# A change to a kernel

A Trainium2 kernel in raw Bass. Each change is traced through the code before it is run; then its result is given, and at the end why.

## The inputs

From the reference program:

~~~python
kernel_name = 'mk_adaln_d2_jaxref_r8_f3b2fb'
~~~

The reference program's inputs, by name, type and shape:

~~~text
L0_attn_x: float32 [2, 1024, 128]
L0_attn_WQ: float32 [128, 128]
L0_attn_WK: float32 [128, 128]
L0_attn_WV: float32 [128, 128]
L0_attn_WO: float32 [128, 128]
L0_ffn_gate_w: float32 [64, 128]
L0_ffn_gate_bias: float32 [64]
L0_ffn_eg_w: float32 [64, 64, 128]
L0_ffn_eu_w: float32 [64, 64, 128]
L0_ffn_ed_w: float32 [64, 128, 64]
L0_ffn_sg_w: float32 [128, 128]
L0_ffn_su_w: float32 [128, 128]
L0_ffn_sd_w: float32 [128, 128]
L0_c: float32 [2, 128]
L0_wmod: float32 [128, 768]
L1_attn_ln0_w: float32 [128]
L1_attn_ln0_b: float32 [128]
L1_attn_ln1_w: float32 [4, 128]
L1_attn_ln1_b: float32 [4, 128]
L1_attn_ln2_w: float32 [4, 128]
L1_attn_ln2_b: float32 [4, 128]
L1_attn_time_decay: float32 [4, 128]
L1_attn_time_first: float32 [4, 128]
L1_attn_tmk: float32 [4, 128]
L1_attn_tmv: float32 [4, 128]
L1_attn_tmr: float32 [4, 128]
L1_attn_Wk: float32 [4, 128, 128]
L1_attn_Wv: float32 [4, 128, 128]
L1_attn_Wr: float32 [4, 128, 128]
L1_attn_Wo: float32 [4, 128, 128]
L1_attn_cmk: float32 [4, 128]
L1_attn_cmr: float32 [4, 128]
L1_attn_Wck: float32 [4, 512, 128]
L1_attn_Wcv: float32 [4, 128, 512]
L1_attn_Wcr: float32 [4, 128, 128]
L1_ffn_gate_w: float32 [128, 8]
L1_ffn_w1: float32 [8, 128, 64]
L1_ffn_w2: float32 [8, 64, 128]
L1_ffn_w3: float32 [8, 128, 64]
L1_c: float32 [2, 128]
L1_wmod: float32 [128, 768]
~~~

## The kernel

This version passes the check below. Parts that the changes do not touch are left out, as marked.

~~~python
import math
from contextlib import ExitStack
import concourse.bass as bass
from concourse import mybir
ALU = mybir.AluOpType
ACT = mybir.ActivationFunctionType
F32 = mybir.dt.float32
BF16 = mybir.dt.bfloat16
AX_X = mybir.AxisListType.X
P = 128
B = 2
S = 1024
T = B * S
NT = T // P
CH = 512
NC = T // CH
H = 16
DK = P // H
HG = 4
NG = B * H // HG
NEG = -1e30
ROWS = 9 * DK
RING = 4
EXP_LN_SET = 6
VECS = ["ln1_w", "ln1_b", "ln2_w", "ln2_b", "time_decay", "time_first", "tmk", "tmv", "tmr", "cmk", "cmr"]
LN1W, LN1B, LN2W, LN2B, DECAY, FIRST, TMK, TMV, TMR, CMK, CMR = range(11)
LAYERS = 4
class Memory:
    def __init__(self, nc, ctx):
        self.nc, self.ctx = nc, ctx
    def sb(self, name, shape, dt=F32):
        return self.ctx.enter_context(self.nc.sbuf_tensor(name, shape, dt))
    def sem(self, name):
        return self.nc.alloc_semaphore(name)
class LnSems:
    def __init__(self, mem):
        self.centred = mem.sem("ln_centred")
        self.squared = mem.sem("ln_squared")
        self.variance = mem.sem("ln_variance")
        self.logged = mem.sem("ln_logged")
        self.rstd = mem.sem("ln_rstd")
        self.scaled = mem.sem("ln_scaled")
def chunk(c, n=CH):
    return slice(c * n, (c + 1) * n)
def load_act_set(nc, act, set_id):
    act.add_instruction(mybir.InstLoadActFuncSet(name=nc.get_next_instruction_name(), act_func_set_id=set_id,
                                                 engine=mybir.EngineType.Activation, ins=[], outs=[]))
def ln_centre(pe, G, n, src, par=None):
    par = n % 2 if par is None else par
    if not isinstance(n, int) or n >= 2:
        pe.wait_ge(G.ln.scaled, n - 1)
    pe.matmul(G.bank[par][:, :], G.centre[:, :], src, start=True, stop=True).then_inc(G.ln.centred, 1)
def ln_variance(pe, G, n, par=None):
    par = n % 2 if par is None else par
    pe.wait_ge(G.ln.squared, n + 1)
    if not isinstance(n, int) or n >= 2:
        pe.wait_ge(G.ln.rstd, n - 1)
    pe.matmul(G.bank[2 + par][:, :], G.mean[:, :], G.sq[:, par, :], start=True, stop=True)\
        .then_inc(G.ln.variance, 1)
def ln_square(act, G, n, par=None):
    par = n % 2 if par is None else par
    act.wait_ge(G.ln.centred, n + 1)
    if not isinstance(n, int) or n >= 2:
        act.wait_ge(G.ln.variance, n - 1)
    act.activation(G.sq[:, par, :], G.bank[par][:, :], ACT.Square).then_inc(G.ln.squared, 1)
def ln_rstd(act, G, n, par=None):
    par = n % 2 if par is None else par
    act.wait_ge(G.ln.variance, n + 1)
    if not isinstance(n, int) or n >= 2:
        act.wait_ge(G.ln.scaled, n - 1)
    act.activation(G.rs[:, par, :], G.bank[2 + par][:, :], ACT.Ln, bias=G.eps[:, 0:1])\
        .then_inc(G.ln.logged, 1)
    act.wait_ge(G.ln.logged, n + 1)
    act.activation(G.rs[:, par, :], G.rs[:, par, :], ACT.Exp, scale=-0.5).then_inc(G.ln.rstd, 1)
def ln_scale(dve, G, n, dst, w, par=None):
    par = n % 2 if par is None else par
    dve.wait_ge(G.ln.rstd, n + 1)
    dve.scalar_tensor_tensor(dst, G.bank[par][:, :], w, G.rs[:, par, :], ALU.mult, ALU.mult)\
        .then_inc(G.ln.scaled, 1)
class Global:
    pass
def stage_setup(nc, G, A):
    mem = G.mem
    with ExitStack() as ctx:
# ... lines 85 to 104 left out
        with nc.Block() as block:
            @block.sync
            def _(sp):
                for c in range(NC):
                    sp.dma_start(x_tok[:, 4 * c:4 * c + 4, :], x_d[:, 4 * c:4 * c + 4, :]).then_inc(x_in[c], 16)
                for i, name in enumerate(["WQ", "WK", "WV", "WO"]):
                    sp.dma_start(w_nat[:, i, :], A["L0_attn_" + name]).then_inc(w_in, 16)
                sp.dma_start(gate_nat[:, :], A["L0_ffn_gate_w"]).then_inc(w_in, 16)
                sp.dma_start(G.gate1[:, :], A["L1_ffn_gate_w"]).then_inc(vec_in, 16)
                sp.dma_start(G.gate_bias[:, :], A["L0_ffn_gate_bias"].rearrange("(o e) -> o e", o=1)
                             .to_broadcast([P, 64])).then_inc(vec_in, 16)
            @block.scalar
            def _(act):
                for i in range(2):
                    with nc.allow_non_contiguous_dma(reason="two columns of 128"):
                        act.dma_start(c_t[:, i, :], A[f"L{i}_c"].rearrange("b p -> p b")).then_inc(c_in, 16)
                    act.dma_start(wmod[:, i, :, :], A[f"L{i}_wmod"].rearrange("k (j m) -> k j m", j=6))\
                        .then_inc(c_in, 16)
                for v, name in enumerate(VECS):
                    act.dma_start(vec_rows[4 * v:4 * v + 4, :], A["L1_attn_" + name]).then_inc(vec_in, 16)
                for v, name in enumerate(["ln0_w", "ln0_b"]):
                    act.dma_start(vec_rows[44 + v:45 + v, :], A["L1_attn_" + name].rearrange("(o c) -> o c", o=1))\
                        .then_inc(vec_in, 16)
# ... lines 128 to 160 left out
            def _(dve):
# ... lines 162 to 194 left out
                for l in range(2):
                    dve.scalar_tensor_tensor(mag[:, l], gates[:, l], -1.0, gates[:, l], ALU.mult, ALU.max)\
                        .then_inc(mod_step, 1)
                dve.tensor_scalar(ones, ones, 1.0, None, ALU.add).then_inc(mod_step, 1)
                dve.wait_ge(mod_step, 5)
                dve.tensor_scalar(mag[:, :, :, :], mag[:, :, :, :], 0.25, None, ALU.max).then_inc(mod_step, 1)
                dve.wait_ge(mod_step, 6)
                for l in range(2):
# ... lines 203 to 270 left out
                def keep(c):
                    for i in range(2):
                        act.wait_ge(qk_psum, 2 * c + i + 1)
                        if c >= 2:
                            act.wait_ge(parts_out[i][c % 2], (16, 48)[i])
                        act.copy(part[:, i, 0, c % 2, :], G.bank[4 + i][:, :]).then_inc(hi_done, 1)
                    act.wait_ge(v_psum, c + 1)
                    for g in range(4):
                        mm = act.copy(G.va[:, 4 * (c // 2) + g, 4 * (c % 2):4 * (c % 2) + 4, :, 0:DK],
                                      G.bank[6][:, :].rearrange("p (t g h d) -> p g t h d", t=4, g=4, h=4)[:, g])
                    mm.then_inc(v_kept, 1)
# ... lines 282 to 306 left out
                        dve.tensor_tensor(part[:, i, 2, c % 2, :], rest[:, i, c % 2, :], part[:, i, 1, c % 2, :],
                                          ALU.subtract).then_inc(lo_done, 1)
                for c in range(NC):
                    b = c // 2
                    ln_scale(dve, G, c, h[:, chunk(c)], ca[:, b:b + 1])
                    dve.wait_ge(G.ln.scaled, c + 1)
                    dve.tensor_scalar(h[:, chunk(c)], h[:, chunk(c)], sa[:, b:b + 1], None, ALU.add)\
                        .then_inc(h_done, 1)
                    if c >= 1:
                        split(c - 1)
                split(NC - 1)
            @block.sync
            def _(sp):
                def store(c):
                    sp.wait_ge(lo_done, 2 * c + 1)
                    sp.dma_start(G.rows_d[0].rearrange("(a d) h t -> (d h) a t", a=3)[:, :, chunk(c)],
                                 part[:, 0, :, c % 2, :]).then_inc(parts_out[0][c % 2], 16)
                    sp.wait_ge(lo_done, 2 * c + 2)
                    for a in range(3):
                        sp.dma_start(G.rows_d[1].rearrange("(r a d) h t -> a (d h) r t", r=3, a=3)[a][:, :, chunk(c)],
                                     part[:, 1, :, c % 2, :]).then_inc(parts_out[1][c % 2], 16)
                store(0)
                store(1)
                for par in range(2):
                    sp.wait_ge(parts_out[0][par], 16)
                    sp.wait_ge(parts_out[1][par], 48)
                sp.wait_ge(G.ones_done, 1)
                load_group(sp, G, 0)
                store(2)
                store(3)
def load_group(sp, G, g):
    heads, tokens = bass.ds(HG * (g % 4), HG), bass.ds((g // 4) * S, S)
    for r in range(3):
        sp.dma_start(G.qa[3 * DK * r:3 * DK * (r + 1), g % RING, :, :], G.rows_d[0][:, heads, tokens])\
            .then_inc(G.qk_in, 16)
    sp.dma_start(G.ka[0:ROWS, g % RING, :, :], G.rows_d[1][:, heads, tokens]).then_inc(G.qk_in, 16)
def stage_attention(nc, G):
    mem = G.mem
    SCALE = 1.0 / math.sqrt(DK)
    PIECES = [(h, i, k0, min(CH, (i + 1) * P - k0), i if k0 == 0 else 4 + i)
              for h in range(HG) for i in range(8) for k0 in range(0, (i + 1) * P, CH)]
    NP = len(PIECES)
    UNITS = [(c, j, p) for c in range(2) for j in range(4 * c + 4) for p in range(2)]
    NU = len(UNITS)
    NQ = NU // 2
    LEAD = 0.84
    reduce_cost = [nk + CH // 4 for _, _, _, nk, _ in PIECES]
    widths = [CH * (c + 1) - max(CH * c, P * j) for c, j, _ in UNITS]
    total_cost, pieces_cost = sum(4 * n for n in widths), sum(reduce_cost)
    SCHED, at, passed, reduced = [], 0, 0, 0
    for u, n in enumerate(widths):
        slots = []
        for cost in (2 * CH, 2 * n, 2 * n if u % 2 else 2 * n):
            passed += cost if slots or u == 0 else 0
            first = at
            while at < NP and reduced < pieces_cost * passed / (LEAD * total_cost):
                reduced += reduce_cost[at]
                at += 1
            slots.append(range(first, at))
        SCHED.append(slots)
    assert at == NP
    TURN = next(u for u in range(NU) if SCHED[u][0].stop == NP) + 2
    PV_C0 = 9
    DEN_C0, OUT_C0 = PV_C0 + 2, PV_C0 + 5
    TAIL_DEN = 2
    with ExitStack() as ctx:
        m = Memory(nc, ctx)
        qa, ka, qk_in = G.qa, G.ka, G.qk_in
        va_g = [m.sb(f"va_g{i}", [P, 8, HG, 32]) for i in range(2)]
        pt = m.sb("pt", [P, 4, 2, CH])
        part_max = m.sb("part_max", [P, HG, 12])
        top = m.sb("top", [P, HG, 8])
        neg = m.sb("neg", [P, 3, HG, 8], BF16)
        neg_rest = m.sb("neg_rest", [P, 2, HG, 8])
        neg_t = m.sb("neg_t", [3 * HG * 8, P], BF16)
        acc = m.sb("acc", [P, 2, CH])
        rden = m.sb("rden", [P, 2, CH])
        v_in = mem.sem("v_in")
        piece_psum, piece_max = mem.sem("piece_psum"), mem.sem("piece_max")
        max_step = mem.sem("max_step")
        neg_turned, neg_kept = mem.sem("neg_turned"), mem.sem("neg_kept")
        neg_in = mem.sem("neg_in")
        score_psum, prob_done, pv_done = mem.sem("score_psum"), mem.sem("prob_done"), mem.sem("pv_done")
        acc_kept, den_psum = mem.sem("acc_kept"), mem.sem("den_psum")
        den_log, den_inv, out_done = mem.sem("den_log"), mem.sem("den_inv"), mem.sem("out_done")
        score_bank = [G.pair[0], G.pair[1]]
        max_bank = [G.bank[4], G.bank[5]]
        acc_bank, misc = G.bank[6], G.bank[7]
        def groups(eng, body):
            body(0, 0, first=True)
            body(1, 1)
            with eng.Fori(1, NG // 2 - 1) as pair:
                for k in range(2):
                    body(2 * pair + k, k)
            body(NG - 2, 0)
            body(NG - 1, 1, last=True)
        with nc.Block() as block:
            @block.sync
            def _(sp):
                def neg_rows(g):
                    sp.wait_ge(neg_kept, g + 1)
                    for a in range(3):
                        sp.dma_start(qa[ROWS + a:ROWS + a + 1, g % RING, :, :].rearrange("o h (t c) -> o (h t) c", c=P),
                                     neg_t[32 * a:32 * a + 32, :]).then_inc(neg_in, 16)
                for g in (1, 2):
                    sp.wait_ge(qk_in, 64 * g)
                    load_group(sp, G, g)
# ... lines 414 to 420 left out
                with sp.Fori(1, NG - 3) as g:
                    scored = NU * g
                    sp.compute_val(scored)
                    sp.wait_ge(qk_in, 64 * (g + 3))
# ... lines 425 to 430 left out
            def _(pool):
                for g in range(2):
                    pool.tensor_copy(va_g[g][:, :, :, :], G.va[:, g, :, :, :]).then_inc(v_in, 1)
                with pool.Fori(1, NG // 2) as pair:
                    for k in range(2):
                        g = 2 * pair + k
                        pool.wait_ge(pv_done, NQ * (g - 1))
                        pool.tensor_copy(va_g[k][:, :, :, :],
                                         G.va[:, bass.ds(g, 1), :, :, :].rearrange("p o t h r -> p (o t) h r"))\
                            .then_inc(v_in, 1)
            @block.tensor
            def _(pe):
                def pieces(g, which):
                    for n in which:
                        h, i, k0, nk, _ = PIECES[n]
                        if not isinstance(g, int) or NP * g + n >= 2:
                            pe.wait_ge(piece_max, NP * g + n - 1)
                        if n == 0:
                            pe.wait_ge(qk_in, 64 * (g + 1))
                        diagonal = k0 + nk == (i + 1) * P
                        bank = max_bank[n % 2]
                        mm = pe.matmul(bank[:, 0:nk], qa[0:ROWS, g % RING, h, chunk(i, P)],
                                       ka[0:ROWS, g % RING, h, k0:k0 + nk], start=True, stop=True)
                        if diagonal:
                            mm = pe.matmul(bank[:, nk - P:nk], G.identb[:, :], G.mask_qk[:, :], start=False, stop=True,
                                           skip_group_check=True)
                        mm.then_inc(piece_psum, 1)
                def scores(g, u):
                    c, j, p = UNITS[u]
                    q0 = max(CH * c, P * j)
                    n = CH * (c + 1) - q0
                    if u == 0:
                        pe.wait_ge(neg_in, 48 * (g + 1))
                    if u >= 2:
                        pe.wait_ge(prob_done, NU * g + u - 1)
                    for k in range(2):
                        out = score_bank[u % 2][:, k, :]
                        diagonal = j >= 4 * c
                        mm = pe.matmul(out[:, 0:n], ka[0:ROWS + 3, g % RING, 2 * p + k, chunk(j, P)],
                                       qa[0:ROWS + 3, g % RING, 2 * p + k, q0:q0 + n], start=True, stop=True)
                        if diagonal:
                            mm = pe.matmul(out[:, 0:P], G.identb[:, :], G.mask_kq[:, :], start=False, stop=True,
                                           skip_group_check=True)
                    mm.then_inc(score_psum, 1)
                def outputs(g, k, q):
                    c, j, _ = UNITS[2 * q]
                    q0 = max(CH * c, P * j)
                    n = CH * (c + 1) - q0
                    pe.wait_ge(prob_done, NU * g + 2 * q + 2)
                    if q == 0:
                        pe.wait_ge(v_in, g + 1)
                    if j == 0 and (not isinstance(g, int) or 2 * g + c):
                        pe.wait_ge(acc_kept, 2 * g + c)
                    for h in range(HG):
                        mm = pe.matmul(acc_bank[32 * h:32 * h + 32, q0 - CH * c:CH], va_g[k][:, j, h, :],
                                       pt[:, 2 * (q % 2) + h // 2, h % 2, 0:n], start=(j == 0),
                                       stop=(j >= 4 * c), skip_group_check=True)
                    mm.then_inc(pv_done, 1)
                def denominators(g, c):
                    pe.wait_ge(acc_kept, 2 * g + c + 1)
                    if not isinstance(g, int) or 2 * g + c:
                        pe.wait_ge(den_log, 2 * g + c)
                    pe.matmul(misc[:, :], G.den_row[:, :], acc[:, c, :], start=True, stop=True).then_inc(den_psum, 1)
                def turn_neg(g):
                    pe.wait_ge(max_step, 6 * (g + 1))
                    pe.transpose(misc[:, :].bitcast(BF16)[0:3 * HG * 8, 0:P], neg[:, :, :, :].rearrange("p a h t -> p (a h t)"),
                                 G.identb[:, :]).then_inc(neg_turned, 1)
                def group(g, k, first=False, last=False):
                    for u in range(NU):
                        if not last:
                            pieces(g + 1, SCHED[u][0])
                            if u == TURN:
                                pe.wait_ge(den_log, 2 * g + 1)
                                turn_neg(g + 1)
                        scores(g, u)
                        if not last:
                            pieces(g + 1, SCHED[u][1])
                        if u % 2 and u >= 3:
                            outputs(g, k, (u - 3) // 2)
                        if not last:
                            pieces(g + 1, SCHED[u][2])
                        if u == DEN_C0:
                            denominators(g, 0)
                        if u == TAIL_DEN and not first:
                            pe.wait_ge(neg_kept, g + 1)
                            denominators(g - 1, 1)
                    outputs(g, k, NQ - 1)
                pieces(0, range(NP))
                turn_neg(0)
                pe.wait_ge(neg_kept, 1)
                groups(pe, group)
                denominators(NG - 1, 1)
            @block.scalar
            def _(act):
                def probabilities(g, u):
                    c, j, p = UNITS[u]
                    n = CH * (c + 1) - max(CH * c, P * j)
                    act.wait_ge(score_psum, NU * g + u + 1)
                    if not isinstance(g, int) or g or u >= 4:
                        act.wait_ge(pv_done, NQ * g + max(0, u // 2 - 1))
                    act.activation(pt[:, u % 4, :, 0:n], score_bank[u % 2][:, :, 0:n], ACT.Exp, scale=SCALE)\
                        .then_inc(prob_done, 1)
                def inverse(g, c):
                    act.wait_ge(den_psum, 2 * g + c + 1)
                    if not isinstance(g, int) or g:
                        act.wait_ge(out_done, 2 * g)
                    act.activation(rden[:, c, :], misc[:, :], ACT.Ln).then_inc(den_log, 1)
                    act.wait_ge(den_log, 2 * g + c + 1)
                    act.activation(rden[:, c, :], rden[:, c, :], ACT.Exp, scale=-1.0).then_inc(den_inv, 1)
                def group(g, k, first=False, last=False):
                    for u in range(NU):
                        probabilities(g, u)
                        if u == DEN_C0 + 1:
                            inverse(g, 0)
                        if u == TAIL_DEN + 1 and not first:
                            inverse(g - 1, 1)
                groups(act, group)
                inverse(NG - 1, 1)
            @block.vector
            def _(dve):
                def pieces(g, which):
                    for n in which:
                        h, i, k0, nk, slot = PIECES[n]
                        dve.wait_ge(piece_psum, NP * g + n + 1)
                        dve.tensor_reduce(part_max[:, h, slot:slot + 1], max_bank[n % 2][:, 0:nk], AX_X, ALU.max)\
                            .then_inc(piece_max, 1)
                def negate(g):
                    dve.wait_ge(piece_max, NP * (g + 1))
                    dve.tensor_tensor(part_max[:, :, 4:8], part_max[:, :, 4:8], part_max[:, :, 8:12], ALU.max)\
                        .then_inc(max_step, 1)
                    dve.wait_ge(max_step, 6 * g + 1)
# ... lines 562 to 572 left out
                def keep_neg(g):
                    dve.wait_ge(neg_turned, g + 1)
                    if not isinstance(g, int) or g:
                        dve.wait_ge(neg_in, 48 * g)
                    dve.tensor_copy(neg_t[:, :], misc[:, :].bitcast(BF16)[0:3 * HG * 8, 0:P]).then_inc(neg_kept, 1)
                def keep_acc(g, c):
                    dve.wait_ge(pv_done, NQ * g + (4, NQ)[c])
                    dve.tensor_copy(acc[:, c, :], acc_bank[:, :]).then_inc(acc_kept, 1)
                def normalise(g, c):
                    dve.wait_ge(den_inv, 2 * g + c + 1)
                    dve.tensor_tensor(G.o[:, g % 4, bass.ds((g // 4) * S + c * CH, CH)], acc[:, c, :], rden[:, c, :],
                                      ALU.mult).then_inc(out_done, 1)
                def group(g, k, first=False, last=False):
                    for u in range(NU):
                        if not last:
                            for which in SCHED[u]:
                                pieces(g + 1, which)
                            if u == TURN:
                                negate(g + 1)
                                keep_neg(g + 1)
                        if u == PV_C0 + 1:
                            keep_acc(g, 0)
                        if u == OUT_C0:
                            normalise(g, 0)
                        if u == 0 and not first:
                            keep_acc(g - 1, 1)
                        if u == TAIL_DEN + 2 and not first:
                            normalise(g - 1, 1)
                pieces(0, range(NP))
                negate(0)
                keep_neg(0)
# ... lines 604 to 606 left out
BIG = 3e38
def stage_router(nc, G):
    mem = G.mem
    E, GROUPS, KEEP_GROUPS, TOP = 64, 8, 4, 6
    PER = E // GROUPS
    with ExitStack() as ctx:
# ... lines 613 to 635 left out
        with nc.Block() as block:
            @block.tensor
            def _(pe):
                def project(c):
                    if c >= 1:
                        pe.wait_ge(x_new, c)
                    for g in range(4):
                        mm = pe.matmul(G.bank[4][:, :], G.wo_t[:, g, :], G.o[:, g, chunk(c)], start=(g == 0), stop=(g == 3))
                    mm.then_inc(wo_psum, 1)
                def logits(c):
                    pe.wait_ge(h_done, c + 1)
                    if c >= 1:
                        pe.wait_ge(exp_done, c)
                    for t in range(4):
                        mm = pe.matmul(G.bank[5][:, chunk(t, E)], G.h[:, chunk(4 * c + t, P)], G.gate0[:, :],
                                       start=True, stop=True)
                    mm.then_inc(logit_psum, 1)
                def turn(c):
                    pe.wait_ge(comb_done, c + 1)
                    if c >= 1:
                        pe.wait_ge(comb_split, 5 * c)
                    for t in range(4):
                        mm = pe.transpose(G.bank[6][0:E, chunk(t, P)], chosen[:, 4 * c + t, :], G.ident[:, :])
                    mm.then_inc(comb_psum, 1)
# ... lines 660 to 671 left out
            def _(act):
                for c in range(NC):
                    ln_square(act, G, n0 + c)
                    ln_rstd(act, G, n0 + c)
                    act.wait_ge(logit_psum, c + 1)
                    act.activation(score[:, 4 * c:4 * c + 4, :],
                                   G.bank[5][:, 0:4 * E].rearrange("p (t e) -> p t e", t=4), ACT.Exp, scale=-1.0)\
                        .then_inc(exp_done, 1)
            @block.vector
            def _(dve):
                count = [0]
                def link(ins):
                    count[0] += 1
                    ins.then_inc(step, 1)
                    dve.wait_ge(step, count[0])
                def residual(c):
                    dve.wait_ge(wo_psum, c + 1)
                    dve.scalar_tensor_tensor(G.x[:, chunk(c)], G.bank[4][:, :], ga[:, c // 2:c // 2 + 1],
                                             G.x[:, chunk(c)], ALU.mult, ALU.add).then_inc(x_new, 1)
                def route(c):
# ... lines 692 to 696 left out
                    link(dve.tensor_tensor(sc, sc, G.gate_bias[:, :].unsqueeze(1).to_broadcast([P, 4, E]), ALU.add))
                    link(dve.tensor_reduce(gmax[:, t4, 0:GROUPS], sc.rearrange("p t (g e) -> p t g e", g=GROUPS), AX_X, ALU.max))
                    for t in range(4 * c, 4 * c + 4):
                        last = dve.max(best[:, t, :], gmax[:, t, 0:GROUPS])
                    link(last)
                    link(dve.tensor_copy(pick[:, t4, 0:KEEP_GROUPS], best[:, t4, 0:KEEP_GROUPS]))
# ... lines 703 to 711 left out
                    for t in range(4 * c, 4 * c + 4):
                        last = dve.max(best6[:, t, :], wide[:, t, 0:E])
                    link(last)
                    link(dve.tensor_copy(pick6[:, t4, 0:TOP], best6[:, t4, 0:TOP]))
# ... lines 716 to 756 left out
            def _(sp):
                for c in range(NC):
                    sp.wait_ge(comb_split, 5 * c + 5)
                    sp.dma_start(G.comb_d[:, :, chunk(c)], part[:, c % 2, :, :]).then_inc(comb_out[c % 2], 16)
                for k in range(2):
                    sp.wait_ge(comb_out[k], 16 * NC // 2)
def stage_experts(nc, G, A):
    mem = G.mem
    STEPS = 33
    with ExitStack() as ctx:
# ... lines 767 to 782 left out
        def steps(eng, body):
            body(0, 0)
            with eng.Fori(0, (STEPS - 3) // 2) as i:
                body(2 * i + 1, 1)
                body(2 * i + 2, 0)
            body(STEPS - 2, 1)
            body(STEPS - 1, 0, last=True)
        def before(s, c):
            return not isinstance(s, int) or 4 * s + c >= 1
        with nc.Block() as block:
            @block.sync
            def _(sp):
                def weights(s, k):
                    e = 2 * (s - 1)
                    for j, name in enumerate(("eg_w", "eu_w")):
                        sp.dma_start(raw[k][:, j, :], A["L0_ffn_" + name].rearrange("e i h -> (e i) h")
                                     [bass.ds(64 * e, P), :]).then_inc(raw_in[k], 16)
                    sp.dma_start(raw[k][:, 2, :].rearrange("h (e i) -> h e i", e=2),
                                 A["L0_ffn_ed_w"][bass.ds(e, 2), :, :].rearrange("e h i -> h e i")).then_inc(raw_in[k], 16)
                def factors(s, k):
                    sp.dma_start(comb6[k][:, :], G.comb_d.rearrange("e a n -> (e a) n")[bass.ds(6 * (s - 1), 6), :])\
                        .then_inc(comb_in[k], 16)
                for j, name in enumerate(("sg_w", "su_w", "sd_w")):
                    sp.dma_start(raw[0][:, j, :], A["L0_ffn_" + name]).then_inc(raw_in[0], 16)
                weights(1, 1)
# ... lines 808 to 819 left out
            def _(pool):
                pool.memset(sel6[:, :], 1.0).then_inc(sel_done, 1)
                pool.memset(one[:, :], 1.0).then_inc(sel_done, 1)
                pool.wait_ge(sel_done, 2)
                pool.affine_select(out=sel6[:, 0:64], in_=sel6[:, 0:64], compare_op=ALU.is_ge, fill=0.0, base=2,
                                   pattern=[[0, 64]], channel_multiplier=-1).then_inc(sel_done, 1)
                pool.affine_select(out=sel6[:, 64:P], in_=sel6[:, 64:P], compare_op=ALU.is_ge, fill=0.0, base=-3,
                                   pattern=[[0, 64]], channel_multiplier=1).then_inc(sel_done, 1)
            @block.tensor
            def _(pe):
                def turn(s, k):
                    pe.wait_ge(raw_in[k], 48 * (s // 2 + 1))
                    pe.wait_ge(w_kept, s)
                    for j in range(3):
                        mm = pe.transpose(t_bank[:, chunk(j, P)], raw[k][:, j, :], G.ident[:, :])
                    mm.then_inc(w_turned, 1)
                def down(s, c, k, first, last):
                    pe.wait_ge(hid_done, 4 * s + c + 1)
                    pe.matmul(y_bank[c][:, :], wt[k][:, 2, :], hid[:, c, :], start=first, stop=last,
                              skip_group_check=True).then_inc(y_psum, 1)
                def step(s, k, last=False):
                    for c in range(NC):
# ... lines 842 to 845 left out
                        pe.matmul(g_bank[:, :], wt[k][:, 0, :], G.h[:, chunk(c)], start=True, stop=True).then_inc(g_psum, 1)
                        if c == 1 and not last:
                            turn(s + 1, 1 - k)
                        if c >= 2:
                            down(s, c - 2, k, isinstance(s, int) and s == 0, last)
                        elif not isinstance(s, int) or s >= 1:
                            down(s - 1, c + 2, 1 - k, isinstance(s, int) and s == 1, False)
                        if before(s, c):
                            pe.wait_ge(gu_done, 4 * s + c)
                        pe.matmul(u_bank[:, :], wt[k][:, 1, :], G.h[:, chunk(c)], start=True, stop=True).then_inc(u_psum, 1)
                        if before(s, c):
                            pe.wait_ge(hid_done, 4 * s + c)
                        if isinstance(s, int) and s == 0:
                            pe.matmul(c_bank[:, :], one[:, 0:P], one[:, :], start=True, stop=True).then_inc(c_psum, 1)
                        else:
                            if c == 0:
                                pe.wait_ge(comb_in[k], 16 * ((s + 1) // 2))
# ... lines 863 to 876 left out
            def _(act):
                def keep_weights(s, k):
                    act.wait_ge(w_turned, s + 1)
                    if not isinstance(s, int) or s >= 2:
                        act.wait_ge(y_psum, 4 * (s - 1))
                    act.copy(wt[k][:, :, :], t_bank[:, 0:3 * P].rearrange("p (j m) -> p j m", j=3)).then_inc(w_kept, 1)
                def step(s, k, last=False):
                    for c in range(NC):
                        act.wait_ge(g_psum, 4 * s + c + 1)
                        if not isinstance(s, int) or 4 * s + c >= 2:
                            act.wait_ge(gu_done, 4 * s + c - 1)
                        act.activation(sg[:, c % 2, :], g_bank[:, :], ACT.Silu).then_inc(silu_done, 1)
                        if c == 1 and not last:
                            keep_weights(s + 1, 1 - k)
                keep_weights(0, 0)
# ... lines 892 to 894 left out
            def _(dve):
                def step(s, k, last=False):
                    for c in range(NC):
                        n = 4 * s + c
                        dve.wait_ge(silu_done, n + 1)
                        dve.wait_ge(u_psum, n + 1)
                        dve.tensor_tensor(gu[:, c % 2, :], sg[:, c % 2, :], u_bank[:, :], ALU.mult).then_inc(gu_done, 1)
                        dve.wait_ge(gu_done, n + 1)
                        dve.wait_ge(c_psum, n + 1)
                        if not isinstance(s, int) or n >= 4:
                            dve.wait_ge(y_psum, n - 3)
                        dve.tensor_tensor(hid[:, c, :], gu[:, c % 2, :], c_bank[:, :], ALU.mult).then_inc(hid_done, 1)
# ... lines 907 to 911 left out
def stage_rwkv_in(nc, G):
    mem = G.mem
    with ExitStack() as ctx:
# ... lines 915 to 921 left out
        CALLS = [(0, 0), (0, 1), (0, 2), (1, 0), (0, 3), (1, 1), (1, 2), (1, 3)]
        with nc.Block() as block:
            @block.tensor
            def _(pe):
                for n, (which, c) in enumerate(CALLS):
                    if which == 1:
                        pe.wait_ge(h_done, c + 1)
                    ln_centre(pe, G, n0 + n, (h if which else G.x)[:, chunk(c)])
                    if n >= 1:
                        ln_variance(pe, G, n0 + n - 1)
                ln_variance(pe, G, n0 + 7)
            @block.scalar
            def _(act):
                for n in range(len(CALLS)):
                    ln_square(act, G, n0 + n)
                    if n >= 1:
                        ln_rstd(act, G, n0 + n - 1)
                ln_rstd(act, G, n0 + 7)
            @block.vector
            def _(dve):
                for n, (which, c) in enumerate(CALLS):
                    bb = c // 2
                    if which == 0:
                        ln_scale(dve, G, n0 + n, h[:, chunk(c)], ca[:, bb:bb + 1])
                        dve.wait_ge(G.ln.scaled, n0 + n + 1)
                        dve.tensor_scalar(h[:, chunk(c)], h[:, chunk(c)], sa[:, bb:bb + 1], None, ALU.add).then_inc(h_done, 1)
                    else:
                        ln_scale(dve, G, n0 + n, G.r[:, chunk(c)], w)
                        dve.wait_ge(G.ln.scaled, n0 + n + 1)
                        dve.tensor_scalar(G.r[:, chunk(c)], G.r[:, chunk(c)], b, None, ALU.add).then_inc(G.r_done, 1)
def stage_rwkv(nc, G, A):
    mem = G.mem
    WK, WV, WR, WO, WCR, WCK, WCV = 0, 1, 2, 3, 4, 5, 9
    NB = 13
    STEPS = 13
    with ExitStack() as ctx:
# ... lines 958 to 986 left out
        def seq(b, q):
            return slice(b * S + q * CH, b * S + (q + 1) * CH)
        with nc.Block() as block:
            @block.sync
            def _(sp):
                with sp.Fori(0, LAYERS) as l:
                    sp.wait_ge(w_turned, 4 * l)
                    one = bass.ds(l, 1)
                    for i, name in enumerate(("Wk", "Wv", "Wr", "Wo", "Wcr")):
                        sp.dma_start(raw[:, i, :], A["L1_attn_" + name][one].rearrange("o a c -> (o a) c"))\
                            .then_inc(w_in, 16)
                    sp.dma_start(raw[:, WCK:WCK + 4, :],
                                 A["L1_attn_Wck"][one].rearrange("o (j f) c -> f (o j) c", f=P)).then_inc(w_in, 16)
                    sp.dma_start(raw[:, WCV:WCV + 4, :].rearrange("p j f -> p (j f)"),
                                 A["L1_attn_Wcv"][one].rearrange("o c f -> (o c) f")).then_inc(w_in, 16)
            @block.tensor
            def _(pe):
                def turn(l):
                    pe.wait_ge(w_in, 112 * (l + 1))
                    pe.wait_ge(relu_done, 16 * l)
                    pe.wait_ge(r_new, 4 * l)
                    for i in range(NB):
                        mm = pe.transpose(G.bank[4 + i // 4][:, chunk(i % 4, P)], raw[:, i, :], G.ident[:, :])
                        if i % 4 == 3 or i == NB - 1:
                            mm.then_inc(w_turned, 1)
                def time_mix(l, b):
# ... lines 1013 to 1019 left out
                    for q in range(2):
                        ch = 4 * l + 2 * b + q
                        pe.wait_ge(mix1, ch + 1)
                        if b == 0 and q == 0:
                            pe.wait_ge(w_kept, 4 * (l + 1))
                        pe.wait_ge(k_kept, ch)
# ... lines 1026 to 1031 left out
                def output(l, b):
                    for q in range(2):
                        pe.wait_ge(wd, STEPS * (2 * l + b + 1))
                        if b == 0:
                            pe.wait_ge((k_kept, v_kept)[q], 4 * l + 4)
                        else:
                            pe.wait_ge(relu_done, 8 * (2 * l + 1))
                        pe.matmul(G.bank[4 + q][:, :], wt[:, WO, :], rw[:, chunk(q)], start=True, stop=True)\
# ... lines 1040 to 1048 left out
                def channel_mix(l, b):
                    u = 2 * l + b
                    def up(q, j):
                        if 4 * q + j >= 2:
                            pe.wait_ge(relu_done, 8 * u + 4 * q + j - 1)
                        pe.matmul(G.bank[4 + j % 2][:, :], wt[:, WCK + j, :], mix[:, 0, q, :], start=True, stop=True)\
                            .then_inc(f_psum, 1)
                    def down(q, j):
                        pe.wait_ge(kf_done, 8 * u + 4 * q + j + 1)
                        if j == 0:
                            if b == 0:
                                pe.wait_ge(sr_done, 2 * l + 2)
                            else:
                                pe.wait_ge(r_new, 4 * l + 2)
                        mm = pe.matmul(G.bank[6 + q][:, :], wt[:, WCV + j, :], kf[:, j, q, :], start=(j == 0), stop=(j == 3))
                        if j == 3:
                            mm.then_inc(kv_psum, 1)
# ... lines 1066 to 1104 left out
                def decays(u):
                    act.wait_ge(wd, STEPS * u + 2)
                    act.activation(e1b[:, :], e1b[:, :], ACT.Exp).then_inc(wa, 1)
                    act.wait_ge(wp, 3 * u + 1)
                    act.activation(e2b[:, :], e2b[:, :], ACT.Exp).then_inc(wa, 1)
                def weights(u):
                    act.wait_ge(wd, STEPS * u + 4)
                    act.activation(e1[:, :], e1[:, :], ACT.Exp).then_inc(wa, 1)
                    act.wait_ge(wd, STEPS * u + 5)
                    act.activation(e2[:, :], e2[:, :], ACT.Exp).then_inc(wa, 1)
                def inverse(u):
                    act.wait_ge(wd, STEPS * u + 11)
                    act.activation(e1[:, :], e1[:, :], ACT.Ln).then_inc(wa, 1)
                    act.wait_ge(wa, 6 * u + 5)
                    act.activation(e1[:, :], e1[:, :], ACT.Exp, scale=-1.0).then_inc(wa, 1)
                def relus(u, q):
                    for j in range(4):
                        f = 8 * u + 4 * q + j
                        act.wait_ge(f_psum, f + 1)
                        if 4 * q + j >= 2:
                            act.wait_ge(kf_done, f - 1)
                        else:
                            act.wait_ge(kf_done, 8 * u)
                        act.activation(rl[:, j % 2, :], G.bank[4 + j % 2][:, :], ACT.Relu).then_inc(relu_done, 1)
                def gate(u):
                    act.wait_ge(cr_psum, u + 1)
                    act.activation(sc[:, :, :], pair[:, 2:4, :], ACT.Sigmoid).then_inc(sc_done, 1)
                    load_act_set(nc, act, EXP_LN_SET)
                def norm2(l, b):
                    n = n0 + 8 * l + 4 + 2 * b
                    for q in range(2):
                        ln_square(act, G, n + q, q)
                    for q in range(2):
                        ln_rstd(act, G, n + q, q)
# ... lines 1139 to 1161 left out
                def recurrence(l, b):
                    u = 2 * l + b
                    pool.wait_ge(wd, STEPS * u + 1)
                    pool.tensor_tensor(e2b[:, :], k_s[:, b, :], pp[:, 1:S + 1], ALU.subtract).then_inc(wp, 1)
                    pool.wait_ge(wa, 6 * u + 4)
                    pool.tensor_tensor(n2[:, :], e2[:, :], v_s[:, b, :], ALU.mult).then_inc(wp, 1)
                    pool.wait_ge(wd, STEPS * u + 9)
                    pool.tensor_tensor(e1[:, :], e1[:, :], bb[:, 0:S], ALU.mult).then_inc(wp, 1)
                def squares(u, q):
                    for j in range(4):
                        f = 8 * u + 4 * q + j
                        pool.wait_ge(relu_done, f + 1)
                        if q == 0 and j == 0:
                            pool.wait_ge(kv_psum, 2 * u)
                        pool.tensor_tensor(kf[:, j, q, :], rl[:, j % 2, :], rl[:, j % 2, :], ALU.mult).then_inc(kf_done, 1)
# ... lines 1177 to 1191 left out
            def _(dve):
                def normed(l, b, q, n, w, bias, hs):
                    ln_scale(dve, G, n, hp[:, b, 1 + q * CH:1 + (q + 1) * CH], vv[:, w:w + 1], q)
                    dve.wait_ge(G.ln.scaled, n + 1)
                    h = hp[:, b, 1 + q * CH:1 + (q + 1) * CH]
                    dve.tensor_scalar(h, h, vv[:, bias:bias + 1], None, ALU.add).then_inc(h_step, 1)
                    dve.wait_ge(h_step, hs + 1)
                    before = hp[:, b, q * CH:(q + 1) * CH]
                    dve.tensor_tensor(diff[:, q, :], h, before, ALU.subtract).then_inc(h_step, 1)
                    dve.wait_ge(h_step, hs + 2)
                    return before
                def time_mix(l, b):
                    for q in range(2):
                        ch = 4 * l + 2 * b + q
                        before = normed(l, b, q, n0 + 8 * l + 2 * b + q, LN1W, LN1B, 16 * l + 4 * b + 2 * q)
                        if b == 0:
                            dve.wait_ge(kv_psum, 4 * l)
                        else:
                            dve.wait_ge(r_psum, ch - 1)
                        for i, tm in enumerate((TMK, TMV, TMR)):
                            last = dve.scalar_tensor_tensor(mix[:, i, q, :], diff[:, q, :], vv[:, tm:tm + 1], before,
                                                            ALU.mult, ALU.add)
                        last.then_inc(mix1, 1)
                def recurrence(l, b):
# ... lines 1216 to 1219 left out
                    dve.wait_ge(k_kept, 4 * l + 2 * b + 2)
                    dve.tensor_tensor_scan(nxt, w.to_broadcast([P, S]), k, -1e38, ALU.add, ALU.max).then_inc(wd, 1)
                    dve.wait_ge(wd, at + 1)
                    dve.scalar_tensor_tensor(e1b[:, :], prev, w, nxt, ALU.add, ALU.subtract).then_inc(wd, 1)
                    dve.scalar_tensor_tensor(qq[:, :], k, first, prev, ALU.add, ALU.max).then_inc(wd, 1)
                    dve.wait_ge(wd, at + 3)
                    dve.tensor_tensor(e1[:, :], prev, qq[:, :], ALU.subtract).then_inc(wd, 1)
                    dve.scalar_tensor_tensor(e2[:, :], k, first, qq[:, :], ALU.add, ALU.subtract).then_inc(wd, 1)
                    dve.wait_ge(v_kept, 4 * l + 2 * b + 2)
                    dve.wait_ge(wa, 6 * u + 2)
                    dve.tensor_tensor(d1[:, :], e2b[:, :], v, ALU.mult).then_inc(wd, 1)
                    dve.wait_ge(wd, at + 6)
                    dve.tensor_tensor_scan(aa[:, 1:S + 1], e1b[:, :], d1[:, :], 0.0, ALU.mult, ALU.add).then_inc(wd, 1)
                    dve.tensor_tensor_scan(bb[:, 1:S + 1], e1b[:, :], e2b[:, :], 0.0, ALU.mult, ALU.add).then_inc(wd, 1)
                    dve.wait_ge(wd, at + 7)
                    dve.wait_ge(wa, 6 * u + 3)
                    dve.tensor_tensor(qq[:, :], e1[:, :], aa[:, 0:S], ALU.mult).then_inc(wd, 1)
                    dve.wait_ge(wp, 3 * u + 2)
                    dve.wait_ge(wd, at + 9)
                    dve.tensor_tensor(qq[:, :], qq[:, :], n2[:, :], ALU.add).then_inc(wd, 1)
                    dve.wait_ge(wp, 3 * u + 3)
                    dve.tensor_tensor(e1[:, :], e1[:, :], e2[:, :], ALU.add).then_inc(wd, 1)
                    dve.wait_ge(wd, at + 10)
                    dve.wait_ge(sr_done, u + 1)
                    dve.tensor_tensor(qq[:, :], qq[:, :], sr[:, b, :], ALU.mult).then_inc(wd, 1)
                    dve.wait_ge(wd, at + 12)
                    dve.wait_ge(wa, 6 * u + 6)
                    dve.tensor_tensor(rw[:, :], qq[:, :], e1[:, :], ALU.mult).then_inc(wd, 1)
# ... lines 1248 to 1264 left out
                def gated(l, b):
                    u = 2 * l + b
                    dve.wait_ge(sc_done, u + 1)
                    for q in range(2):
                        dve.wait_ge(kv_psum, 2 * u + q + 1)
                        dve.tensor_tensor(kvs[:, q, :], sc[:, q, :], G.bank[6 + q][:, :], ALU.mult).then_inc(kv_step, 1)
                        dve.wait_ge(kv_step, 2 * u + q + 1)
                        dve.tensor_tensor(G.r[:, seq(b, q)], G.r[:, seq(b, q)], kvs[:, q, :], ALU.add).then_inc(r_new, 1)
# ... lines 1273 to 1277 left out
                with dve.Fori(0, LAYERS) as l:
# ... lines 1279 to 1282 left out
                    for i in range(2, 4):
                        dve.wait_ge(w_turned, 4 * l + i + 1)
                        dve.tensor_copy(wt[:, 4 * i:4 * i + (4 if i == 2 else 1), :].rearrange("p j m -> p (j m)"),
                                        G.bank[4 + i][:, 0:(4 if i == 2 else 1) * P]).then_inc(w_kept, 1)
                    dve.wait_ge(vec_done, 2 * l + 2)
                    time_mix(l, 0)
# ... lines 1289 to 1295 left out
def stage_last(nc, G, A, out):
    mem = G.mem
    E, TOP = 8, 2
    PAIRS = E // 2
    with ExitStack() as ctx:
# ... lines 1301 to 1325 left out
        NN = PAIRS * NC
# ... lines 1327 to 1329 left out
            def _(sp):
                for dst, name in ((w1, "w1"), (w3, "w3")):
                    sp.dma_start(dst[:, :, :], A["L1_ffn_" + name].rearrange("e d h -> d e h")).then_inc(w_in, 16)
                sp.dma_start(w2[:, :, :], A["L1_ffn_w2"].rearrange("(p e) h d -> (e h) p d", e=2)).then_inc(w_in, 16)
                sp.wait_ge(split_done, 5)
                sp.dma_start(G.comb1_d[:, :, :], part[:, :, :]).then_inc(comb_out, 16)
                sp.wait_ge(comb_out, 16)
                sp.dma_start(comb6[:, :, :], G.comb1_d.rearrange("(p e) a n -> (e a) p n", e=2)).then_inc(comb_in, 16)
                for c in range(NC):
                    sp.wait_ge(o_kept, c + 1)
                    sp.dma_start(out_d[:, 4 * c:4 * c + 4, :], o_tok[:, 4 * c:4 * c + 4, :]).then_inc(o_out, 16)
                sp.wait_ge(o_out, 16 * NC)
            @block.gpsimd
            def _(pool):
                pool.memset(sel6[:, :], 1.0).then_inc(sel_done, 1)
                pool.wait_ge(sel_done, 1)
                pool.affine_select(out=sel6[:, 0:64], in_=sel6[:, 0:64], compare_op=ALU.is_ge, fill=0.0, base=2,
                                   pattern=[[0, 64]], channel_multiplier=-1).then_inc(sel_done, 1)
                pool.affine_select(out=sel6[:, 64:P], in_=sel6[:, 64:P], compare_op=ALU.is_ge, fill=0.0, base=-3,
                                   pattern=[[0, 64]], channel_multiplier=1).then_inc(sel_done, 1)
            @block.tensor
            def _(pe):
                def logits(c):
                    pe.wait_ge(h_done, c + 1)
                    for t in range(4 * c, 4 * c + 4):
                        mm = pe.matmul(G.bank[4][:, chunk(t, E)], G.h[:, chunk(t, P)], G.gate1[:, :], start=True, stop=True)
                    mm.then_inc(logit_psum, 1)
                def down(n):
                    c = n % NC
                    pe.wait_ge(hid_done, n + 1)
                    pe.matmul(G.bank[c][:, :], w2[:, n // NC, :], hid[:, n % 2, :], start=(n < NC), stop=(n >= NN - NC),
                              skip_group_check=True).then_inc(y_psum, 1)
# ... lines 1362 to 1404 left out
                def silu(n):
                    act.wait_ge(gs_done, n + 1)
                    act.activation(sg[:, n % 2, :], gs[:, n % 2, :], ACT.Silu).then_inc(silu_done, 1)
# ... lines 1408 to 1418 left out
                def link(ins):
                    count[0] += 1
                    ins.then_inc(step, 1)
                    dve.wait_ge(step, count[0])
# ... lines 1423 to 1463 left out
                def join(n):
                    dve.wait_ge(silu_done, n + 1)
                    dve.wait_ge(us_done, n + 1)
                    if n >= 2:
                        dve.wait_ge(y_psum, n - 1)
                    dve.tensor_tensor(hid[:, n % 2, :], sg[:, n % 2, :], us[:, n % 2, :], ALU.mult).then_inc(hid_done, 1)
# ... lines 1470 to 1486 left out
def dump(nc, G, out, buf):
    s = G.mem.sem("dumped")
    with nc.Block() as block:
        @block.sync
        def _(sp):
            sp.dma_start(out.rearrange("b s c -> (b s c)").rearrange("(p n) -> p n", p=P), buf).then_inc(s, 16)
            sp.wait_ge(s, 16)
def build(nc, A, out, stop=99):
    G = Global()
    with ExitStack() as ctx:
        mem = G.mem = Memory(nc, ctx)
        psum = ctx.enter_context(nc.psum_tensor("psum", [P, 8, CH], F32))
# ... lines 1499 to 1523 left out
        G.comb_d = nc.dram_tensor("comb_parts", [64, 3, T], BF16).ap()
        G.psum3 = psum
        G.comb1_d = nc.dram_tensor("comb1_parts", [8, 3, T], BF16).ap()
        G.rows_d = [nc.dram_tensor("rows_q", [3 * DK, H, T], BF16).ap(),
                    nc.dram_tensor("rows_k", [ROWS, H, T], BF16).ap()]
# ... lines 1529 to 1562 left out
_INS = ['L0_attn_x', 'L0_attn_WQ', 'L0_attn_WK', 'L0_attn_WV', 'L0_attn_WO', 'L0_ffn_gate_w', 'L0_ffn_gate_bias',
# ... lines 1564 to 1568 left out
def kernel(**inputs):
    import numpy as _np
    import concourse.bacc as _bacc
    from concourse.bass_utils import run_bass_kernel_spmd as _run
    nc = _bacc.Bacc("TRN2", target_bir_lowering=False, num_devices=1)
    arrays, aps = {}, {}
    for name in _INS:
        arrays["in_" + name] = _np.ascontiguousarray(inputs[name])
        aps[name] = nc.dram_tensor("in_" + name, arrays["in_" + name].shape, F32, kind="ExternalInput").ap()
    out = nc.dram_tensor("out_x", (B, S, P), F32, kind="ExternalOutput").ap()
    build(nc, aps, out)
    return _run(nc, [arrays], core_ids=[0]).results[0]["out_x"]
~~~

## The check

Each version is built for the chip and then run in the instruction-level simulator with its race detector on. The run must end, and the outputs must be finite and agree with the reference within bounds. A version can fail by a data race, a semaphore race, a deadlock, NaN or inf, wrong values, a read of memory that it has not written, or a refusal by the build. The simulator fills memory that was never written with NaN and refuses most reads of bytes that still belong to an earlier tile.

## Change 1, to the kernel above

~~~diff
--- before.py
+++ after.py
@@ -349,23 +349,14 @@
     UNITS = [(c, j, p) for c in range(2) for j in range(4 * c + 4) for p in range(2)]
     NU = len(UNITS)
     NQ = NU // 2
-    LEAD = 0.84
-    reduce_cost = [nk + CH // 4 for _, _, _, nk, _ in PIECES]
-    widths = [CH * (c + 1) - max(CH * c, P * j) for c, j, _ in UNITS]
-    total_cost, pieces_cost = sum(4 * n for n in widths), sum(reduce_cost)
-    SCHED, at, passed, reduced = [], 0, 0, 0
-    for u, n in enumerate(widths):
-        slots = []
-        for cost in (2 * CH, 2 * n, 2 * n if u % 2 else 2 * n):
-            passed += cost if slots or u == 0 else 0
-            first = at
-            while at < NP and reduced < pieces_cost * passed / (LEAD * total_cost):
-                reduced += reduce_cost[at]
-                at += 1
-            slots.append(range(first, at))
-        SCHED.append(slots)
+    SCHED, at = [], 0
+    for u in range(NU):
+        front = range(at, min(NP, at + (6 if u == 0 else 1)))
+        back = range(front.stop, min(NP, front.stop + 1))
+        SCHED.append((front, back))
+        at = back.stop
     assert at == NP
-    TURN = next(u for u in range(NU) if SCHED[u][0].stop == NP) + 2
+    TURN = next(u for u in range(NU) if SCHED[u][0].stop == NP) + 1
     PV_C0 = 9
     DEN_C0, OUT_C0 = PV_C0 + 2, PV_C0 + 5
     TAIL_DEN = 2
@@ -507,8 +498,6 @@
                             pieces(g + 1, SCHED[u][1])
                         if u % 2 and u >= 3:
                             outputs(g, k, (u - 3) // 2)
-                        if not last:
-                            pieces(g + 1, SCHED[u][2])
                         if u == DEN_C0:
                             denominators(g, 0)
                         if u == TAIL_DEN and not first:
~~~

### Trace

1. Diff hunks.
 - Hunk 1 replaces the cost-driven `SCHED` of three slots per unit by two slots, `(front, back)`. It drops `LEAD`, `reduce_cost`, `widths`, `total_cost`, `pieces_cost`. `TURN` becomes the first unit whose front stops at `NP`, plus 1. Touched through it: `max_bank` (banks 4 and 5), `misc` (bank 7), `piece_psum`, `piece_max`, `max_step`, `neg_turned`, `neg_kept`, `part_max`.
 - Hunk 2 removes `pieces(g + 1, SCHED[u][2])` after `outputs` on the tensor queue.

2. The constants. Per head, i = 0..3 gives one piece each and i = 4..7 gives two, so 12 per head and `NP` = 48. `UNITS` has 8 for c = 0 and 16 for c = 1, so `NU` = 24 and `NQ` = 12.

3. The new loop by hand. u = 0: front = 0..5, back = 6, at = 7. u = 1: front = 7, back = 8, at = 9. In general at = 7 + 2u after unit u. u = 11: front 27, back 28, at = 29. u = 20: front 45, back 46, at = 47. u = 21: front = range(47, 48), back = range(48, 48), at = 48. u = 22 and 23 give empty ranges with stop 48. `assert at == NP` holds. The first front stop equal to 48 is at u = 21, so `TURN` = 22, below 24, and the turn is executed once per group. Each of 0..47 appears exactly once, in order.

4. Does some printed user still index slot 2? The tensor queue uses `SCHED[u][0]` and, after hunk 2, `SCHED[u][1]`. The vector queue uses `for which in SCHED[u]`, which adapts to two entries. The printed lines hold no other use of the dropped names; lines 414 to 420, 425 to 430, 562 to 572 and 604 to 606 are left out.

5. Are all pieces issued before the turn? Tensor order inside u = 21: front piece 47, scores, empty back, `outputs(g, k, 9)`. At u = 22: empty front, `pe.wait_ge(den_log, 2 * g + 1)`, `turn_neg(g + 1)`, whose wait is `max_step` 6(g + 2). The vector queue at u = 22 runs `negate(g + 1)`, waiting for `piece_max` 48(g + 2), which its own 48 reductions met by u = 21. Had the turn come in u = 21, it would follow that front anyway, so 22 has slack. The middle of `negate` is left out; its count of six per group is the one that `turn_neg` waits for, and its lines do not change.

6. Bank handshake in `pieces`. Piece N = 48(g+1) + n writes `max_bank[n % 2]` after `piece_max` reaches N - 1, meaning that reduction N - 2, the bank's last reader, is done. 48 is even, so parity continues across groups: n = 0 waits for N - 1, which covers piece 46 of the previous group in bank 4. The vector side waits `piece_psum` N + 1. Neither depends on the slot, so the six consecutive pieces at u = 0 simply alternate banks under these waits. The diagonal second matmul still stands directly behind its first.

7. Can the two queues now block each other? Group g, u = 0: tensor issues six pieces, each released by the vector queue, which begins u = 0 with those same reductions. The vector queue then wants piece 6, the back slot, behind `scores(g, 0)`. That one waits `neg_in` 48(g + 1), from `neg_rows(g)` after `neg_kept` g + 1, which the vector queue incremented at u = 22 of the previous group (or in the prologue for g = 0). No dependence on piece 6, so no cycle. Only then does the vector queue reach `keep_acc(g - 1, 1)`, waiting `pv_done` 12g. `outputs(g-1, k, 11)` stands before this group on the tensor queue. Then tensor's u = 3 `outputs(g, k, 0)` waits `acc_kept` 2g, met by that copy.

8. The middle trip, u = 9 to 14. Tensor u = 9 issues `outputs` q = 3, making `pv_done` 12g + 4. Vector u = 10 reduces pieces 25 and 26, then `keep_acc(g, 0)` waits for exactly that value. Tensor issues both pieces in u = 10. At u = 11, `outputs` q = 4 has j = 0, c = 1 and waits `acc_kept` 2g + 1. The copy at vector u = 10 needs nothing later, and the back piece 28 of u = 11 is ahead of `outputs` on the tensor queue. `denominators(g, 0)` follows at u = 11. Scalar does `inverse(g, 0)` after probability 12, which needs `scores(g, 12)`, which needs `prob_done` 24g + 11, set by probability 10. Vector's `normalise(g, 0)` at u = 14 waits `den_inv`; its own two pieces of u = 14 come first, and tensor's back piece there is behind `scores(g, 14)`, needing only probability 12. The scalar queue gets there before `inverse(g, 0)`. No cycle.

9. Is the later turn safe on bank 7? Before `turn_neg(g + 1)` writes `misc`, the last reader is the Ln of `inverse(g, 0)`, number 2g + 1 of `den_log`, and the tensor queue waits for it. The previous `keep_neg(g)` read is covered by `pe.wait_ge(neg_kept, g + 1)` at u = 2, or by the wait for 1 before the groups when first. The next writer, `denominators(g, 1)`, comes at u = 2 of group g + 1 behind `neg_kept` g + 2. The PSUM page of the Trainium skill makes overlapping accesses of two engines to one bank and quadrant an error; here each change of engine is behind a completion wait.

10. Shared SBUF around the move. `part_max` is rewritten by `pieces(g + 2, ...)` at the next u = 0. Could that overlap `negate(g + 1)`'s reads? Between them stands `keep_neg(g + 1)`, waiting `neg_turned`, which follows `max_step` 6(g + 2), so the whole chain is complete. The same wait protects `neg`. `neg_t` is overwritten after `neg_in` 48(g + 1), the DMA of the earlier group, requested long ago. `neg_t` for the next group is sent by `neg_rows(g + 1)` and gated at `scores(g + 1, 0)`; the sync queue now gets `neg_kept` about two units before the group's end. That costs waiting time only.

11. Sync queue. The loop's `scored = NU * g` names a whole-group count, with the lines using it left out. `load_group(g + 3)` reuses the slot of group g - 1; its pieces are still all reduced by u = 21 of group g - 2, and its scores by the end of group g - 1. `pieces(g + 1)` still starts at u = 0 with n = 0 waiting `qk_in` 64(g + 2). The old schedule also started at u = 0 (three pieces with `passed` = 1024), so the point at which loads are first needed stays where it was.

12. Last and first groups. `last=True` skips pieces and turn on both queues under the same condition, so counts end at 48·NG for pieces and NG for `neg_turned`. Hunk 2 removes no wait except those inside the moved piece calls, which reappear in the two remaining slots.

13. Weighing. The order of pieces is identical on both queues, no count changes, and every bank handshake in `pieces` is by piece number. The riskiest access is the moved transpose into `misc` at u = 22, closed by `pe.wait_ge(den_log, 2 * g + 1)` before it and `pe.wait_ge(neg_kept, g + 1)` ahead of the next denominator. The forecast is a pass, with the left-out sync lines as the remaining doubt.

Verdict before the run: it passes the check (chance of passing: 95 in 100).

### Result

The version passed the check.

## Why change 1 passed

A near version deadlocked:

~~~text
DeadlockException: Deadlock detected!
simulate(): machine quiescent with 52 timeline(s) still parked — deadlock:
  core 0 I-1083: parked on SemWait { wait: SyncWait { sync_type: semaphore, id: 150, ant_name: Some("neg_in"), wait_mode: sem_ge_imm, wait_value: Some(96), wait_reg: None }, receive_overhead_ns: 29 }
  core 0 I-1106: parked on DeviceAc
~~~

From that version to this one:

~~~diff
--- before.py
+++ after.py
@@ -350,21 +350,12 @@
     NU = len(UNITS)
     NQ = NU // 2
-    LEAD = 1.0
-    reduce_cost = [nk + CH // 4 for _, _, _, nk, _ in PIECES]
-    widths = [CH * (c + 1) - max(CH * c, P * j) for c, j, _ in UNITS]
-    total_cost, pieces_cost = sum(4 * n for n in widths), sum(reduce_cost)
-    SCHED, at, passed, reduced = [], 0, 0, 0
-    for u, n in enumerate(widths):
-        slots = []
-        for cost in (2 * CH, 2 * n, 2 * n if u % 2 else 2 * n):
-            passed += cost if slots or u == 0 else 0
-            first = at
-            while at < NP and reduced < pieces_cost * passed / (LEAD * total_cost):
-                reduced += reduce_cost[at]
-                at += 1
-            slots.append(range(first, at))
-        SCHED.append(slots)
+    SCHED, at = [], 0
+    for u in range(NU):
+        front = range(at, min(NP, at + (6 if u == 0 else 1)))
+        back = range(front.stop, min(NP, front.stop + 1))
+        SCHED.append((front, back))
+        at = back.stop
     assert at == NP
-    TURN = next(u for u in range(NU) if SCHED[u][0].stop == NP) + 2
+    TURN = next(u for u in range(NU) if SCHED[u][0].stop == NP) + 1
     PV_C0 = 9
     DEN_C0, OUT_C0 = PV_C0 + 2, PV_C0 + 5
@@ -508,6 +499,4 @@
                         if u % 2 and u >= 3:
                             outputs(g, k, (u - 3) // 2)
-                        if not last:
-                            pieces(g + 1, SCHED[u][2])
                         if u == DEN_C0:
                             denominators(g, 0)
~~~

The easiest way to break this change is the unit chosen for the turn. `turn_neg`, `negate` and `keep_neg` of the next group run only under `if u == TURN`, and `u` runs over `range(NU)`, 0 to 23. The fixed schedule stops its front at 48 first at u = 21, so `+ 1` gives `TURN` = 22, and both queues reach it.

The near version shows the other case. With `LEAD = 1.0`, `total_cost` is 36864, `pieces_cost` is 24576 and the last piece costs 640, so it needs `passed` above 35904. At the front of u = 21 `passed` is 35840, so the piece goes to a later slot of that unit. The first front that stops at 48 is that of u = 22, and `+ 2` gives 24, which `u` never equals. `neg_kept` then stays at 1 and `neg_rows(1)` never sends its DMAs. `pe.wait_ge(neg_in, 48 * (g + 1))` at g = 1 asks for 96, the value in the message. `assert at == NP` does not notice. The rule comes from the code: the turn must fall inside `range(NU)`.

In the passing version all 48 pieces are reduced by u = 21, ahead of `negate`, and both queues walk the same pieces in order under waits by piece number.

On a chip. No chip run of this version is shown, and a pass in the simulator leaves that open.

The trace in hindsight. The forecast was right. Step 3 decided it: it computes `TURN` = 22, sets it "below 24", and concludes that the turn runs once per group, which is what the near version lacked. The closing step instead calls the transpose into `misc` the riskiest access; that is closed by its waits but is not what broke nearby. Step 5 takes the six increments of `negate` from lines partly left out, and steps 11 and 13 leave the sync lines open; the pass settles those doubts for the simulator only.

To carry over. When a change reschedules work and an action fires at a computed loop index, compute that index and check that it lies inside the loop's range, and after the last item it depends on. An assert that all items are scheduled does not cover this.
